# A change to a kernel

A Trainium2 kernel in raw Bass. Each change is traced through the code before it is run; then its result is given, and at the end why.

## The inputs

From the reference program:

~~~python
kernel_name = 'mk_macaron_d2_jaxref_r8_6e0142'
~~~

The reference program's inputs, by name, type and shape:

~~~text
L0_attn_x: float32 [8, 256, 128]
L0_attn_ln_gamma: float32 [128]
L0_attn_ln_beta: float32 [128]
L0_attn_w_qkv: float32 [128, 3072]
L0_attn_w_out: float32 [1024, 128]
L0_attn_b_out: float32 [128]
L0_ffn_ew: float32 [6, 3]
L0_ffn_act_w: float32 [6]
L0_ffn_We: float32 [20, 128, 128]
L0_ffn_be: float32 [20, 128]
L0_ffn_Wq: float32 [6, 128, 128]
L0_ffn_Wk: float32 [6, 128, 128]
L0_ffn_Wv: float32 [6, 128, 128]
L0_ffn_Wo: float32 [6, 128, 128]
L0_ffn_ln_g: float32 [128]
L0_ffn_ln_b: float32 [128]
L1_attn_in_proj_w: float32 [512, 128]
L1_attn_conv1d_w: float32 [256, 1, 4]
L1_attn_conv1d_bias: float32 [256]
L1_attn_x_proj_w: float32 [96, 256]
L1_attn_dt_proj_w: float32 [256, 64]
L1_attn_dt_proj_b: float32 [256]
L1_attn_A_log: float32 [256, 16]
L1_attn_D: float32 [256]
L1_attn_conv1db_w: float32 [256, 1, 4]
L1_attn_conv1db_bias: float32 [256]
L1_attn_x_projb_w: float32 [96, 256]
L1_attn_dt_projb_w: float32 [256, 64]
L1_attn_dt_projb_b: float32 [256]
L1_attn_A_b_log: float32 [256, 16]
L1_attn_D_b: float32 [256]
L1_attn_out_proj_w: float32 [128, 256]
L1_attn_fft_conv_w: float32 [512, 512, 5]
L1_attn_fft_conv_b: float32 [512]
L1_ffn_gate_w: float32 [128, 8]
L1_ffn_w1: float32 [8, 128, 64]
L1_ffn_w2: float32 [8, 64, 128]
L1_ffn_w3: float32 [8, 128, 64]
~~~

## The kernel

This version passes the check below. Parts that the changes do not touch are left out, as marked.

~~~python
from contextlib import ExitStack
import numpy as np
import concourse.bass as bass
from concourse import mybir
F32 = mybir.dt.float32
ALU = mybir.AluOpType
ACT = mybir.ActivationFunctionType
AX = mybir.AxisListType
P = 128
D = 128
B, N = 8, 256
TOK = B * N
TT = TOK // P
NODES = 6
HEADS, DH = 8, 16
# ... lines 16 to 26 left out
class Kernel:
    def __init__(self, nc, d, ctx):
        self.nc, self.d, self.ctx, self.sems = nc, d, ctx, {}
        self.x = self.sb("x", [P, TT, D])
        self.xT = self.sb("xT", [P, TOK])
        self.ident = self.sb("ident", [P, P])
        self.eps = self.sb("eps", [P, 1])
        self.eps6 = self.sb("eps6", [P, 1])
# ... lines 35 to 38 left out
    def sb(self, name, shape, ctx=None, dt=F32):
        return (ctx or self.ctx).enter_context(self.nc.sbuf_tensor(f"sb_{name}", shape, dt))
    def psum(self, name, shape, ctx, dt=F32):
# ... lines 42 to 45 left out
    def sem(self, name, ctx):
        if id(ctx) not in self.sems:
            self.sems[id(ctx)] = []
            ctx.callback(self.clear, id(ctx))
        self.sems[id(ctx)].append(self.nc.alloc_semaphore(name=name))
        return self.sems[id(ctx)][-1]
class Front:
    def __init__(self, k, tag, ctx, banks, y, twice=False, affine=None):
# ... lines 54 to 56 left out
        self.sd_sb = k.sem(f"{tag}_n_sd_sb", ctx)
        self.rs_sb = k.sem(f"{tag}_n_rs_sb", ctx)
        self.y_sb = k.sem(f"{tag}_n_y_sb", ctx)
        self.tp_ps = k.sem(f"{tag}_n_tp_ps", ctx)
        self.xT_sb = k.sem(f"{tag}_n_xT_sb", ctx)
    def root(self):
        k = self.k
        k.nc.scalar.activation(k.sd[:, :], k.mv[:, :, 1], ACT.Sqrt, scale=self.scale, bias=self.eps[:, :]).then_inc(self.sd_sb, 1)
    def invert(self, dve):
        k = self.k
        dve.wait_ge(self.sd_sb, 1)
        k.nc.vector.reciprocal(k.rs[:, :], k.sd[:, :]).then_inc(self.rs_sb, 1)
        dve.wait_ge(self.rs_sb, 1)
# ... lines 70 to 83 left out
    def evacuate(self, act, pair):
# ... lines 85 to 90 left out
        else:
            k.nc.scalar.activation(dst, self.banks[pair], ACT.Copy).then_inc(self.xT_sb, 1)
BF16 = mybir.dt.bfloat16
RUNS = (3, 2, 1)
ROWS = sum(RUNS) * DH
MAXROWS = 3 * HEADS
class FfnWeights:
    def __init__(self, k, ctx):
        self.wq = k.sb("ffn_wq", [P, NODES, D], ctx)
        self.wk = k.sb("ffn_wk", [P, NODES, D], ctx)
        self.wv = k.sb("ffn_wv", [P, NODES, D], ctx)
        self.we = k.sb("ffn_we", [P, NODES, D], ctx)
        self.wo = k.sb("ffn_wo", [P, NODES, D], ctx)
        self.bq = k.sb("ffn_bq", [P, NODES], ctx)
        self.bk = k.sb("ffn_bk", [P, NODES], ctx)
# ... lines 106 to 123 stand in the diff
        beq = k.sb("prep_beq", [P, NODES], ctx)
        ps = k.psum("prep_ps", [P, 8, 512], ctx)
        loaded = k.sem("prep_loaded", ctx)
        scaled = k.sem("prep_scaled", ctx)
        products = k.sem("prep_products", ctx)
        biases = k.sem("prep_biases", ctx)
        kept = k.sem("prep_kept", ctx)
        bv_sb = k.sem("prep_bv_sb", ctx)
# ... lines 132 to 165 stand in the diff
            nc.vector.memset(k.eps[:, :], LN_EPS)
            nc.vector.memset(k.eps6[:, :], FFN_EPS)
            nc.vector.memset(k.eps2[:, :], LN_EPS * LN_EPS)
            dve.wait_ge(x_loaded, 16)
            for t in range(TT):
                nc.vector.bn_stats(stats[:, t, :], k.x[:, t, :]).then_inc(stats_sb, 1)
# ... lines 172 to 178 stand in the diff
            for c in range(NODES):
                dve.wait_ge(products, c + 1)
# ... lines 181 to 188 stand in the diff
            nc.vector.tensor_tensor(w.bq[:, :], pb[:, :, 0], ewq[:, :], ALU.mult)
            nc.vector.tensor_tensor(w.bk[:, :], pb[:, :, 1], ew[:, 1, :], ALU.mult)
            nc.vector.tensor_tensor(beq[:, :], be[:, 0, :], ew[:, 0, :], ALU.mult).then_inc(chain, 1)
            dve.wait_ge(bvo_ps, 1)
            nc.vector.tensor_tensor(bvo[:, :], ps[:, 7, 0:NODES], aw[:, :], ALU.mult).then_inc(chain, 1)
            dve.wait_ge(chain, 2)
            nc.vector.tensor_tensor(w.bo[:, :], bvo[:, :], beq[:, :], ALU.add)
ITEMS = NODES * B
SCORE_LAG, MAX_LAG, EXP_LAG, SUM_LAG, OUT_LAG = 2, 3, 4, 5, 6
TAIL_LAG = OUT_LAG + 1
STACKS = 5
class Item:
    def __init__(self, n):
        self.n = n
        self.c, self.b = divmod(n, B)
# ... lines 204 to 210 stand in the diff
        qf = k.sb(f"{tag}_qf", [P, 2, 2, N], ctx)
        parts = k.sb(f"{tag}_parts", [P, 2, 6, N], ctx, BF16)
        r1 = k.sb(f"{tag}_r1", [P, 2, N], ctx)
        stack = k.sb(f"{tag}_stack", [P, STACKS, 2, HEADS, N], ctx, BF16)
        scr = [nc.dram_tensor(f"{tag}_scr{i}", (6, P, N), BF16).ap() for i in range(2)]
        v = k.sb(f"{tag}_v", [P, 2, 2, HEADS, SLOT], ctx)
        mx = k.sb(f"{tag}_mx", [P, 2, 2, HEADS], ctx)
        nmx = k.sb(f"{tag}_nmx", [P, 2, HEADS], ctx)
        mr = k.sb(f"{tag}_mr", [P, 2, HEADS], ctx)
        mp = k.sb(f"{tag}_mp", [P, 2, 3, HEADS], ctx, BF16)
        mrow = k.sb(f"{tag}_mrow", [MAXROWS, 2, N], ctx, BF16)
# ... lines 222 to 229 left out
        mv6 = k.sb(f"{tag}_mv6", [P, B, 2, 2], ctx)
        sd6 = k.sb(f"{tag}_sd6", [P, B, 2], ctx)
# ... lines 232 to 236 left out
        act_bank = k.psum(f"{tag}_a", [P, 512], ctx)
        mix_bank = k.psum(f"{tag}_d", [P, 512], ctx)
        mrow_ps = act_bank[0:MAXROWS, N:N + N // 2].bitcast(BF16)
# ... lines 240 to 243 left out
        s = {n: k.sem(f"{tag}_{n}", ctx) for n in names}
        graph = ExitStack()
        block = graph.enter_context(nc.Block())
        steps = range(ITEMS + TAIL_LAG)
        front = Front(k, tag, ctx, [t_bank[i // 2][:, i % 2 * 2:i % 2 * 2 + 2, :].rearrange("p a n -> p (a n)") for i in range(B // 2)], ny)
        rooted = {3: range(0, 4), 5: range(4, 6), 6: range(6, 7), 7: range(7, 8)}
        added = {3: (0, 1), 4: (2, 3), 5: (4, 5), 6: (6,), 7: (7,)}
        def ending(step, lag):
            n = step - lag - (ITEMS - B)
            return n if 0 <= n < B else None
        def tokens(t, item):
            return t[:, item.b * N:(item.b + 1) * N]
        @block.sync
# ... lines 257 to 262 stand in the diff
                    sp.wait_ge(s["lo_sb"], f.n + 1)
                    if f.n >= 2:
                        sp.wait_ge(s["stack0"], 16 * len(RUNS) * (f.n - 1))
                        sp.wait_ge(s["stack1"], 16 * len(RUNS) * (f.n - 1))
                    sp.dma_start(out.rearrange("t p n -> p t n"), parts[:, f.two, :, :]).then_inc(s["scr_in"], 16)
                    sp.wait_ge(s["scr_in"], 16 * (f.n + 1))
                    for g in range(NG):
                        if f.n >= STACKS:
                            sp.wait_ge(s["st_ps"], 4 * (f.n - STACKS) + 2 * g + 2)
                        row = 0
                        for n in RUNS:
                            src = bass.AP(out.tensor, g * GROUP * N,
                                          [[HEADS * N, n * DH], [(6 - n) * P * N, 2], [N, GROUP], [1, N]])
                            sp.dma_start(stack[row:row + n * DH, f.n % STACKS, :, g * GROUP:(g + 1) * GROUP, :], src)\
                                .then_inc(s[f"stack{g}"], 16)
                            row += n * DH
        @block.tensor
        def _(pe):
            def scores(a, j):
                g, half, pair = j // 4, j // 2 % 2, j % 2
                if j % 4 == 0:
                    pe.wait_ge(s[f"stack{g}"], 16 * len(RUNS) * (a.n + 1))
                if a.n * 8 + j >= 2:
                    pe.wait_ge(s["mx_sb"], a.n * 8 + j - 1)
                if j == 1 and ending(a.n + SCORE_LAG, TAIL_LAG) is not None:
                    pe.wait_ge(s["ty_sb"], ending(a.n + SCORE_LAG, TAIL_LAG) + 1)
# ... lines 289 to 293 left out
            def scores_t(e, i):
                g, half = divmod(i, 2)
                if i == 0:
                    pe.wait_ge(s["m_in"], 16 * (e.n + 1))
# ... lines 298 to 303 left out
                for h in range(GROUP):
                    last = nc.tensor.matmul(t_bank[i % 2][:, h, :],
                                            stack[:, e.n % STACKS, 1, g * GROUP + h, half * P:(half + 1) * P],
                                            stack[:, e.n % STACKS, 0, g * GROUP + h, :], start=True, stop=True)
                last.then_inc(s["st_ps"], 1)
            def queries(f):
# ... lines 310 to 315 left out
                elif f.n:
                    pe.wait_ge(s["qf_sb"], f.n)
                src = node_sources(f.c)[0]
                for i, wt in enumerate((w.wq, w.wk)):
# ... lines 320 to 344 stand in the diff
                        last = nc.tensor.matmul(act_bank[:, half * P:(half + 1) * P],
                                                x[:, e.b * N + half * P:e.b * N + (half + 1) * P], w.wv[:, e.c, :],
                                                start=True, stop=True)
                    last.then_inc(s["v_ps"], 1)
            def context(u):
                e, m = (Item(x) if x < ITEMS else None for x in (u.n + 1, u.n + 2))
                pe.wait_ge(s["pt_sb"], u.n * 4 + 4)
                if e:
                    pe.wait_ge(s["v_sb"], e.n + 1)
                    if m:
                        pe.wait_ge(s["mrow_sb"], m.n + 1)
                elif u.n:
# ... lines 357 to 364 left out
                last.then_inc(s["ctx_ps"], 1)
            def context_tok(o):
                pe.wait_ge(s["cs_sb"], o.n + 1)
# ... lines 368 to 376 left out
            def context_back(o):
# ... lines 378 to 381 left out
                last.then_inc(s["cb_ps"], 1)
            def output(o):
# ... lines 384 to 389 left out
                nc.tensor.matmul(mix_bank[:, 0:N], w.wo[:, o.c, :], cf[:, :], start=False, stop=True).then_inc(s["out_ps"], 1)
            def tail(r):
                pe.wait_ge(s["node_sb"], ITEMS - B + r + 1)
                pe.wait_ge(s["mx_sb"], 8 * min(ITEMS, ITEMS - B + r + TAIL_LAG - SCORE_LAG))
# ... lines 394 to 401 left out
            for step in steps:
# ... lines 403 to 406 left out
                if ending(step, TAIL_LAG) is not None:
                    tail(ending(step, TAIL_LAG))
# ... lines 409 to 413 left out
                    scores(a, 0)
                if e:
                    scores_t(e, 0)
                if a:
# ... lines 418 to 425 stand in the diff
                    queries(f)
                if a:
                    scores(a, 2)
                if e:
# ... lines 430 to 448 left out
        def _(act):
            def exponent(e, i):
                g, half = divmod(i, 2)
                act.wait_ge(s["st_ps"], e.n * 4 + i + 1)
                if e.n >= 2 and i == 0:
                    act.wait_ge(s["ctx_ps"], e.n - 1)
                nc.scalar.activation(pt[:, e.two, g, half, :, :], t_bank[i % 2][:, :, :], ACT.Exp).then_inc(s["pt_sb"], 1)
            front.root()
            front.evacuate(act, 0)
            for step in steps:
                f, m, e = ffn_item(step, 0), ffn_item(step, MAX_LAG), ffn_item(step, EXP_LAG)
                u, o = ffn_item(step, SUM_LAG), ffn_item(step, OUT_LAG)
                if o:
                    act.wait_ge(s["ctx_ps"], o.n + 1)
                    if o.n:
                        act.wait_ge(s["ct_ps"], o.n)
                    nc.scalar.activation(cs[:, :, :].rearrange("p g n -> p (g n)"), act_bank[:, :], ACT.Copy)\
                        .then_inc(s["cs_sb"], 1)
                if u:
# ... lines 468 to 480 stand in the diff
                        act.wait_ge(s["out_ps"], o.n)
                    nc.scalar.activation(cf[:, :], act_bank[:, 0:N], ACT.Copy).then_inc(s["cf_sb"], 1)
                if f:
                    act.wait_ge(s["qk_ps"], f.n + 1)
                    if f.n >= 2:
                        act.wait_ge(s["r1_sb"], f.n - 1)
                    for i, bias in enumerate((w.bq, w.bk)):
# ... lines 488 to 493 stand in the diff
                        act.wait_ge(s["st_ps"], 4 * (m.n - STACKS) + 4)
                    else:
                        act.wait_ge(s["rows_set"], m.n + 1)
# ... lines 497 to 517 stand in the diff
                if step < 2:
                    for pair in range(1 + step, 2 + 2 * step):
                        front.evacuate(act, pair)
        @block.vector
        def _(dve):
            def row_max(a, j):
                g, half, pair = j // 4, j // 2 % 2, j % 2
                dve.wait_ge(s["s_ps"], a.n * 8 + j + 1)
                if a.n >= 2 and j == 0:
                    dve.wait_ge(s["nmx_sb"], a.n - 1)
                head = g * GROUP + pair * 2
                nc.vector.tensor_reduce(mx[:, a.two, half, head:head + 2], s_bank[j % 2][:, :, :], AX.X, ALU.max)\
                    .then_inc(s["mx_sb"], 1)
            def normalize(o):
                dve.wait_ge(s["ct_ps"], o.n + 1)
                ct = mix_bank[:, :].rearrange("p (g a h e) -> p g a h e", g=NG, a=2, h=GROUP)
                nc.vector.reciprocal(rsum[:, :, :, :], ct[:, :, :, :, SUMROW]).then_inc(s["rsum_sb"], 1)
                dve.wait_ge(s["rsum_sb"], o.n + 1)
                if o.n:
                    dve.wait_ge(s["cb_ps"], o.n)
                for half in range(2):
                    last = nc.vector.tensor_tensor(
                        cn[:, half, :, :, :], ct[:, :, half, :, 0:DH],
                        rsum[:, :, half, :].rearrange("p g (h o) -> p g h o", o=1).broadcast_to([P, NG, GROUP, DH]),
                        ALU.mult)
                last.then_inc(s["cn_sb"], 1)
            def center(r):
# ... lines 545 to 550 left out
                last.then_inc(s["mv6_sb"], 1)
                dve.wait_ge(s["mv6_sb"], r + 1)
# ... lines 553 to 557 left out
            def add(r):
                dve.wait_ge(s["sd6_sb"], r + 1)
                nc.vector.reciprocal(rs6[:, r, :], sd6[:, r, :]).then_inc(s["rs6_sb"], 1)
# ... lines 561 to 563 left out
                for t in (2 * r, 2 * r + 1):
                    nc.vector.scalar_tensor_tensor(k.x[:, t, :], ty[:, r, t % 2, :], rs6[:, r, t % 2:t % 2 + 1], k.x[:, t, :],
                                                   ALU.mult, ALU.add).then_inc(s["x_sb"], 1)
                for t in (2 * r, 2 * r + 1):
                    dve.wait_ge(s["x_sb"], t + 1)
                    nc.vector.bn_stats(stx[:, r % 2, t % 2, :], k.x[:, t, :]).then_inc(s["stx_sb"], 1)
                for t in (2 * r, 2 * r + 1):
# ... lines 571 to 585 stand in the diff
                if ending(step, TAIL_LAG) is not None:
                    center(ending(step, TAIL_LAG))
                if o:
                    normalize(o)
                for j in range(8):
                    if a:
                        row_max(a, j)
                    if o and j == 4:
# ... lines 594 to 601 stand in the diff
        def _(pool):
            def negate(m):
                pool.wait_ge(s["mx_sb"], m.n * 8 + 8)
                if m.n:
                    pool.wait_ge(s["mp_sb"], m.n)
                nc.gpsimd.tensor_scalar(nmx[:, :, :], mx[:, m.two, :, :], -1.0, None, ALU.mult).then_inc(s["nmx_sb"], 1)
                pool.wait_ge(s["nmx_sb"], m.n + 1)
                if m.n:
                    pool.wait_ge(s["m_ps"], m.n)
                nc.gpsimd.tensor_copy(mp[:, :, 0, :], nmx[:, :, :]).then_inc(s["m1_sb"], 1)
                pool.wait_ge(s["m1_sb"], m.n + 1)
                nc.gpsimd.tensor_tensor(mr[:, :, :], nmx[:, :, :], mp[:, :, 0, :], ALU.subtract).then_inc(s["mr_sb"], 1)
                pool.wait_ge(s["mr_sb"], m.n + 1)
                nc.gpsimd.tensor_copy(mp[:, :, 1, :], mr[:, :, :]).then_inc(s["m2_sb"], 1)
                pool.wait_ge(s["m2_sb"], m.n + 1)
                nc.gpsimd.tensor_tensor(mp[:, :, 2, :], mr[:, :, :], mp[:, :, 1, :], ALU.subtract).then_inc(s["mp_sb"], 1)
            def split(f):
# ... lines 619 to 621 left out
                nc.gpsimd.tensor_copy(parts[:, f.two, 0:6:5, :], qf[:, f.two, :, :]).then_inc(s["hi_sb"], 1)
# ... lines 623 to 628 left out
                nc.gpsimd.tensor_copy(parts[:, f.two, 1:5:3, :], r1[:, :, :]).then_inc(s["mid_sb"], 1)
# ... lines 630 to 632 left out
            nc.gpsimd.memset(v[:, :, :, :, SUMROW:SLOT], 0.0).then_inc(s["v_zero"], 1)
            pool.wait_ge(s["v_zero"], 1)
            nc.gpsimd.memset(v[:, :, :, :, SUMROW:SUMROW + 1], 1.0).then_inc(s["v_zero"], 1)
            for step in steps:
# ... lines 637 to 641 left out
                if step == ITEMS - B:
                    pool.wait_ge(s["gb_in"], 16)
                    nc.gpsimd.tensor_scalar(gb[:, :, :], gb[:, :, :], 0.5, None, ALU.mult).then_inc(s["gb_sb"], 1)
                    pool.wait_ge(s["gb_sb"], 1)
                if ITEMS - B <= step < ITEMS:
                    xs = k.x[:, 2 * (step - ITEMS + B):2 * (step - ITEMS + B) + 2, :]
                    nc.gpsimd.tensor_tensor(xs, xs, gb[:, 1:2, :].broadcast_to([P, 2, D]), ALU.add).then_inc(s["xb_sb"], 1)
        graph.close()
HA, DA = 16, 64
QUADS = HA // 4
HALF = DA // 2
UNITS_A = B * QUADS
SOFT_LAG, TURN_LAG, PROJ_LAG = 2, 3, 4
# ... lines 655 to 659 left out
        self.two = n % 2
def attn_unit(step, lag):
    return Unit(step - lag) if 0 <= step - lag < UNITS_A else None
class AttnWeights:
    def __init__(self, k, ctx):
        self.wqk = k.sb("at_wqk", [P, 4, QUADS, P], ctx)
        self.wv = k.sb("at_wv", [P, HA * DA], ctx)
        self.wo = k.sb("at_wo", [P, HA // 2, D], ctx)
        self.rope = k.sb("at_rope", [P, 2, N], ctx)
        self.bo = k.sb("at_bo", [P, D], ctx)
        self.gb = k.sb("at_gb", [P, 2], ctx)
        self.loads = [(self.wqk, "wqk"), (self.wv, "wv1"), (self.wo, "wout"), (self.rope, "rope"), (self.gb, "at_gb")]
        self.loaded = k.sem("at_loaded", ctx)
def attn_phase(k, a):
    nc, d = k.nc, k.d
    wqk, wv, wo, rope, bo = a.wqk, a.wv, a.wo, a.rope, a.bo
    with ExitStack() as ctx:
# ... lines 677 to 679 left out
        mx = k.sb("at_mx", [P, 2, 8], ctx)
# ... lines 681 to 688 left out
        sc = [k.psum(f"at_sc{h}", [P, 2, N], ctx) for h in range(4)]
# ... lines 690 to 694 left out
        s = {n: k.sem(f"at_{n}", ctx) for n in names}
# ... lines 696 to 701 left out
        def _(pe):
# ... lines 703 to 711 left out
            def values(f, o):
                if o:
                    pe.wait_ge(s["x_sb"], o.n + 1)
                elif f.n:
                    pe.wait_ge(s["v_sb"], f.n)
# ... lines 717 to 719 left out
                last.then_inc(s["v_ps"], 1)
            def scores(m):
# ... lines 722 to 726 left out
                for qh in range(2):
                    for half in range(2):
                        for h in range(4):
                            rows = slice(h * HALF, (h + 1) * HALF)
# ... lines 731 to 743 left out
            def context(t):
# ... lines 745 to 747 left out
                if f:
                    pe.wait_ge(s["v_sb"], f.n + 1)
# ... lines 750 to 767 left out
            pe.wait_ge(a.loaded, 16 * (len(a.loads) + 1))
# ... lines 769 to 792 left out
        def _(dve):
            def rotate(f, which):
                dve.wait_ge(s["proj_ps"], 2 * f.n + which + 1)
                if f.n:
                    dve.wait_ge(s["rot_sb"], 4 * f.n - 2 + 2 * which)
                for i in range(2):
# ... lines 799 to 812 stand in the diff
                dve.wait_ge(s["pr_sb"], 4 * m.n + 2 * pair + 2)
                nc.vector.reciprocal(rinv[:, m.two, 4 * pair:4 * pair + 4], rsum[:, m.two, 4 * pair:4 * pair + 4])\
                    .then_inc(s["rinv_sb"], 1)
            def normalize(m):
                dve.wait_ge(s["rinv_sb"], 2 * m.n + 1)
                for i in range(4):
                    last = nc.vector.tensor_scalar(pr[:, m.two, i, :], pr[:, m.two, i, :], rinv[:, m.two, i:i + 1],
                                                   None, ALU.mult)
                last.then_inc(s["pn01_sb"], 1)
            def add(o):
# ... lines 823 to 825 left out
                else:
                    dve.wait_ge(s["bias"], 1)
# ... lines 828 to 830 left out
            def moments(b):
                dve.wait_ge(s["x_sb"], QUADS * (b + 1))
                for i in range(2):
                    nc.vector.bn_stats(stx[:, b % 2, i, :], k.x[:, 2 * b + i, :]).then_inc(s["stx_sb"], 1)
                for i in range(2):
                    dve.wait_ge(s["stx_sb"], 2 * b + i + 1)
                    nc.vector.bn_aggr(k.mv[:, 2 * b + i, :], stx[:, b % 2, i, :])
            front.invert(dve)
            for b in range(2):
                front.center(dve, b)
            dve.wait_ge(a.loaded, 16 * (len(a.loads) + 1))
            for step in steps:
# ... lines 843 to 869 stand in the diff
                pool.wait_ge(s["rope_sb"], 2 * f.n + which + 1)
                if f.n >= 2:
                    pool.wait_ge(s["sc_ps"], f.n - 1)
                nc.gpsimd.tensor_tensor(rot[:, f.two, which, 0, :], turned[:, which, 0, 0, :], turned[:, which, 1, 1, :],
                                        ALU.subtract).then_inc(s["rot_sb"], 1)
                nc.gpsimd.tensor_tensor(rot[:, f.two, which, 1, :], turned[:, which, 0, 1, :], turned[:, which, 1, 0, :],
                                        ALU.add).then_inc(s["rot_sb"], 1)
            def normalize(m):
                pool.wait_ge(s["rinv_sb"], 2 * m.n + 2)
                for i in range(4, 8):
                    last = nc.gpsimd.tensor_scalar(pr[:, m.two, i, :], pr[:, m.two, i, :], rinv[:, m.two, i:i + 1],
                                                   None, ALU.mult)
                last.then_inc(s["pn23_sb"], 1)
            for step in steps:
# ... lines 884 to 890 left out
                if step == 0:
                    pool.wait_ge(front.y_sb, B)
                    nc.gpsimd.tensor_tensor(k.x[:, :, :], k.x[:, :, :],
                                            bo[:, :].rearrange("p (o d) -> p o d", o=1).broadcast_to([P, TT, D]), ALU.add)\
                        .then_inc(s["bias"], 1)
        @block.scalar
        def _(act):
            def evacuate(t, h):
# ... lines 899 to 901 left out
                nc.scalar.activation(pt[:, h, :, :], tp[h % 2][:, :, :], ACT.Copy).then_inc(s["pt_sb"], 1)
            def context(o):
# ... lines 904 to 906 left out
                nc.scalar.activation(cx[:, o.two, :, :], vc[:, :, :], ACT.Copy).then_inc(s["cx_sb"], 1)
            def exponent(m, h):
# ... lines 909 to 911 left out
                for i in (2 * h, 2 * h + 1):
                    last = nc.scalar.activation(pr[:, m.two, i, :], sc[h][:, i % 2, :], ACT.Exp, scale=scale,
                                                bias=nmx[:, m.two, i:i + 1], accum_out=rsum[:, m.two, i:i + 1])
                last.then_inc(s["pr_sb"], 1)
            act.wait_ge(a.loaded, 16 * (len(a.loads) + 1))
            front.root()
            front.evacuate(act, 0)
            for step in steps:
# ... lines 920 to 933 left out
                if f:
                    act.wait_ge(s["v_ps"], f.n + 1)
                    if f.n >= VBUFS:
                        act.wait_ge(s["cx_ps"], f.n - VBUFS + 1)
                    nc.scalar.activation(v[:, f.n % VBUFS, :, :, :],
                                         vc[:, :, :].rearrange("p a (h e) -> p a h e", h=4), ACT.Copy).then_inc(s["v_sb"], 1)
# ... lines 940 to 945 left out
def moe_phase(k, tag, following=None):
# ... lines 947 to 949 left out
    with ExitStack() as ctx:
# ... lines 951 to 955 left out
        mx = k.sb(f"{tag}_mx", [P, TT], ctx)
# ... lines 957 to 974 left out
        s = {n: k.sem(f"{tag}_{n}", ctx) for n in names}
        block = ctx.enter_context(nc.Block())
        loads = [(wg, "gate_w"), (w1, "w1"), (w3, "w3"), (w2, "w2")]
# ... lines 978 to 986 left out
        def _(sp):
            for t, n in loads:
                sp.dma_start(t[tuple([slice(None)] * len(t.shape))], d[n]).then_inc(s["loaded"], 16)
            if following:
                for t, n in following.loads:
                    sp.dma_start(t[tuple([slice(None)] * len(t.shape))], d[n]).then_inc(following.loaded, 16)
                sp.dma_start(following.wc[:, :, :, :], d["cvr"].partition_broadcast(P)).then_inc(following.loaded, 16)
        @block.tensor
        def _(pe):
            for b in range(B):
                front.turn(pe, b)
            pe.wait_ge(s["loaded"], 16 * len(loads))
# ... lines 999 to 1021 left out
            def two(pair):
# ... lines 1023 to 1038 left out
        def _(pool):
# ... lines 1040 to 1044 left out
            def multiply(t, p):
# ... lines 1046 to 1048 left out
                nc.gpsimd.tensor_tensor(h[:, p, :], u1[:, p, :], u3[:, p, :], ALU.mult).then_inc(s["h_sb"], 1)
            def two(pair):
# ... lines 1051 to 1063 left out
        def _(act):
# ... lines 1065 to 1069 left out
            def step(t, p):
# ... lines 1071 to 1073 left out
                nc.scalar.activation(hT[:, p, :, :], tp[p][:, :, :], ACT.Copy).then_inc(s["hT_sb"], 1)
            schedule(act, step)
        @block.vector
        def _(dve):
# ... lines 1078 to 1103 left out
            def finish(t, p):
# ... lines 1105 to 1107 left out
                nc.vector.scalar_tensor_tensor(xs, yv, 0.5, xs, ALU.mult, ALU.add).then_inc(s["x_sb"], 1)
# ... lines 1109 to 1122 left out
            def two(pair):
# ... lines 1124 to 1181 left out
        self.loads = [(self.win, "win"), (self.cvb, "cvb"), (self.xpw, "xpw"), (self.dtw, "dtw"), (self.dtb, "dtb"),
                      (self.an, "alog"), (self.dp, "dp"), (self.wop, "wop"), (self.pick, "pick"), (self.fa, "fa"),
                      (self.gm, "gm"), (self.gi, "gi"), (self.cw, "cw"), (self.cb, "cb")]
        self.loaded = k.sem("mb_loaded", ctx)
def mamba_phase(k, w):
# ... lines 1187 to 1189 left out
    with ExitStack() as ctx:
# ... lines 1191 to 1416 left out
        def _(act):
            def front(f, slot):
# ... lines 1419 to 1425 left out
                elif slot in (2, 4):
# ... lines 1427 to 1430 left out
                    nc.scalar.activation(bcf[:, :], w_bank[:, 0, :], ACT.Copy).then_inc(s["bcf_sb"], 1)
                    nc.scalar.activation(dts[:, :], w_bank[:, 1, :], ACT.Copy).then_inc(s["dts_sb"], 1)
# ... lines 1433 to 1442 left out
            def softplus(f):
# ... lines 1444 to 1449 left out
                nc.scalar.activation(e[:, :, :, :], e[:, :, :, :], ACT.Ln, bias=1.0).then_inc(s["ln_sb"], 1)
# ... lines 1451 to 1462 left out
            def frequency(m, slot):
                seen = m.b * FREQ
                if slot == 0:
                    for c in range(DC):
                        act.wait_ge(s["f_ps"], seen + 2 + c)
                        nc.scalar.activation(yk[:, c, :], f_bank[(1 + c) % 2][:, :], ACT.Copy).then_inc(s["f_sb"], 1)
# ... lines 1469 to 1494 left out
            def step(f, m, o):
# ... lines 1496 to 1498 left out
                if o:
                    act.wait_ge(s["sq2_sb"], o.b + 1)
                    nc.scalar.activation(vv[:, :, :], vv[:, :, :], ACT.Sqrt).then_inc(s["v_sb"], 1)
                for slot in range(UNITS):
# ... lines 1503 to 1512 left out
                    if o and slot == 0:
                        act.wait_ge(s["zo_sb"], o.b + 1)
                        act.wait_ge(s["v_sb"], o.b + 1)
# ... lines 1516 to 1518 left out
                    if o and slot == 2:
                        act.wait_ge(s["mv_sb"], DC * (o.b + 1))
                        nc.scalar.activation(sd[:, :], mv[:, :, 1], ACT.Sqrt, bias=k.eps[:, :]).then_inc(s["sd_sb"], 1)
                    if o and slot == 3:
                        act.wait_ge(s["nm_sb"], o.b + 1)
                        for c in range(DC):
                            last = nc.scalar.activation(vv[:, c, :], vv[:, c, :], ACT.Identity, scale=rs[:, c:c + 1],
                                                        bias=nm[:, c:c + 1])
# ... lines 1527 to 1538 left out
            act.wait_ge(w.loaded, LOADS)
# ... lines 1540 to 1544 left out
        def _(dve):
# ... lines 1546 to 1572 left out
            def scan(m, un):
# ... lines 1574 to 1585 left out
                for c in range(DC):
                    flat = hb[:, c, :, :].rearrange("p i n -> p (i n)")
                    dve.wait_ge(s["dbu_sb"], DC * (n - 1) + c + 1)
                    nc.vector.tensor_tensor_scan(flat, da[:, un % 2, c, :, :].rearrange("p i n -> p (i n)"), flat, 0.0,
                                                 ALU.mult, ALU.add).then_inc(s["scan_sb"], 1)
                dve.wait_ge(s["c_ps"], n)
                for c in range(DC):
                    dve.wait_ge(s["scan_sb"], DC * (n - 1) + c + 1)
                    nc.vector.tensor_tensor(hb[:, c, :, :], hb[:, c, :, :], c_bank[:, :, :], ALU.mult).then_inc(s["hc_sb"], 1)
# ... lines 1595 to 1603 left out
            def energy(o):
                dve.wait_ge(s["f_sb"], FREQ * (o.b + 1))
                nc.vector.scalar_tensor_tensor(vv[:, :, :], sq[:, :, 0:N], 1.0, sq[:, :, N:2 * N], ALU.mult, ALU.add).then_inc(s["sq2_sb"], 1)
            def strengths(o):
                n = o.b + 1
                nc.vector.tensor_reduce(zm[:, :], sz[:, o.parity, :, :], AX.X, ALU.max).then_inc(s["zmax"], 1)
                dve.wait_ge(s["zmax"], n)
                since(dve, "vz_sb", n - 1)
                nc.vector.scalar_tensor_tensor(zo[:, :], zm[:, :], -1.0, zm[:, :], ALU.mult, ALU.max).then_inc(s["zo_sb"], 1)
# ... lines 1613 to 1627 left out
            def moments(o):
                n = o.b + 1
                yf = ys[:, o.parity, :, :]
                dve.wait_ge(s["st_sb"], DC * n)
                for c in range(DC):
                    nc.vector.bn_aggr(mv[:, c, :], st[:, c, :]).then_inc(s["mv_sb"], 1)
            def combine(o):
# ... lines 1635 to 1640 left out
                nc.vector.scalar_tensor_tensor(nm[:, :], mv[:, :, 0], -1.0, rs[:, :], ALU.mult, ALU.mult).then_inc(s["nm_sb"], 1)
# ... lines 1642 to 1689 left out
            dve.wait_ge(w.loaded, LOADS)
# ... lines 1691 to 1699 left out
            nc.vector.tensor_scalar(an[:, :, :, :], an[:, :, :, :], -1.0, None, ALU.mult).then_inc(s["consts"], 1)
# ... lines 1701 to 1728 left out
def store_phase(k):
    nc = k.nc
    with ExitStack() as ctx:
        stored = k.sem("stored", ctx)
        block = ctx.enter_context(nc.Block())
        @block.sync
        def _(sp):
            sp.dma_start(k.d["out"], k.x[:, :, :]).then_inc(stored, 16)
            sp.wait_ge(stored, 16)
def program(nc, d):
    with ExitStack() as ctx:
        k = Kernel(nc, d, ctx)
        with ExitStack() as ffn_ctx:
# ... lines 1742 to 1749 stand in the diff
            mw = MambaWeights(k, mamba_ctx)
            moe_phase(k, "m3", mw)
            mamba_phase(k, mw)
        moe_phase(k, "m5")
        store_phase(k)
def layout(i):
    f = np.float32
    a = {n: np.asarray(v) for n, v in i.items()}
    x = a["L0_attn_x"].reshape(TT, P, D).transpose(1, 0, 2)
    edges = np.array([node_sources(c)[1] for c in range(NODES)])
    we = a["L0_ffn_We"][edges]
    def by_dim(w):
        return w.reshape(NODES, D, HEADS, DH).transpose(1, 0, 3, 2).reshape(D, NODES, D)
# ... lines 1763 to 1768 left out
    rows = lambda m: m.reshape(-1, P, m.shape[1]).transpose(1, 0, 2)
# ... lines 1770 to 1772 left out
    def both(forward, backward):
        v = np.stack([m[forward], m[backward]])
        return v.reshape(2, DC, P, *v.shape[2:]).transpose(2, 0, 1, *range(3, v.ndim + 1))
    xpw = np.zeros((P, 2, DC, 2, P), f)
    for r, n in enumerate(("x_proj_w", "x_projb_w")):
        wt = m[n].T.reshape(DC, P, DT_RANK + 2 * STATE).transpose(1, 0, 2)
        for i in range(3):
            xpw[:, r, :, 0, i * 2 * STATE:(i + 1) * 2 * STATE] = wt[:, :, DT_RANK:]
        xpw[:, r, :, 1, :DT_RANK] = wt[:, :, :DT_RANK]
    dtw = np.zeros((P, 2, CH_I), f)
    dtw[:DT_RANK] = np.stack([m["dt_proj_w"].T, m["dt_projb_w"].T], 1)
    w13 = {n: a[f"L1_ffn_{n}"].transpose(1, 0, 2).reshape(D, EXPERTS * HID) for n in ("w1", "w3")}
# ... lines 1785 to 1799 stand in the diff
        "wv1": wqkv[:, 2].reshape(D, HA * DA),
        "wout": a["L0_attn_w_out"].reshape(HA // 2, P, D).transpose(1, 0, 2),
        "b_out": a["L0_attn_b_out"],
        "rope": rope,
        "win": a["L1_attn_in_proj_w"].T,
        "cvr": np.stack([m["conv1d_w"][:, 0].T, m["conv1db_w"][:, 0].T]),
# ... lines 1806 to 1836 left out
~~~

## The check

Each version is built for the chip and then run in the instruction-level simulator with its race detector on. The run must end, and the outputs must be finite and agree with the reference within bounds. A version can fail by a data race, a semaphore race, a deadlock, NaN or inf, wrong values, a read of memory that it has not written, or a refusal by the build. The simulator fills memory that was never written with NaN and refuses most reads of bytes that still belong to an earlier tile. The race detector takes semaphore waits and drains, with what follows from them, as order. Queue order serves between TensorE's matmuls and transposes, except in the row-tile case below; on another engine it does not order a compute instruction's write after an earlier compute instruction's read, whatever the distance. It also counts as data races, when nothing orders them, two engines on one PSUM bank and 32-partition quadrant, reads included; two matmuls from different row tiles of one tiling mode into one bank and quadrant; and two Pool instructions in which different Q7 cores both read or both write the same 16 partitions, the cores being counted from each operand's start partition. A wait on an engine's compute instruction covers its earlier compute instructions. Most reads of SBUF or PSUM bytes last written under another tensor's name are refused, padding included.

## Change 1, to the kernel above

~~~diff
--- before.py
+++ after.py
@@ -106,18 +106,14 @@
         self.bo = k.sb("ffn_bo", [P, NODES], ctx)
         self.identb = k.sb("ffn_identb", [P, P], ctx, BF16)
         self.hot = k.sb("ffn_hot", [P, HEADS], ctx)
-def ffn_prepare(k, w, a):
+def ffn_prepare(k, w):
     nc, d = k.nc, k.d
     with ExitStack() as ctx:
-        weT = k.sb("prep_weT", [P, 3, NODES, D], ctx)
-        wq = k.sb("prep_wq", [P, NODES, D], ctx)
-        wk = k.sb("prep_wk", [P, NODES, D], ctx)
-        wv = k.sb("prep_wv", [P, NODES, D], ctx)
-        wo = k.sb("prep_wo", [P, NODES, D], ctx)
-        we = k.sb("prep_we", [P, NODES, D], ctx)
-        be = k.sb("prep_be", [P, 3, NODES], ctx)
-        ew = k.sb("prep_ew", [P, 3, NODES], ctx)
-        aw = k.sb("prep_aw", [P, NODES], ctx)
+        wn = k.sb("prep_wn", [P, NODES, 8, D], ctx)
+        vec = k.sb("prep_vec", [P, 7 * NODES], ctx)
+        be = vec[:, 0:3 * NODES].rearrange("p (a c) -> p a c", a=3)
+        ew = vec[:, 3 * NODES:6 * NODES].rearrange("p (a c) -> p a c", a=3)
+        aw = vec[:, 6 * NODES:7 * NODES]
         ewq = k.sb("prep_ewq", [P, NODES], ctx)
         bv = k.sb("prep_bv", [P, NODES], ctx)
         bvo = k.sb("prep_bvo", [P, NODES], ctx)
@@ -132,34 +128,34 @@
         bvo_ps = k.sem("prep_bvo_ps", ctx)
         chain = k.sem("prep_chain", ctx)
         x_loaded = k.sem("prep_x_loaded", ctx)
+        vec_loaded = k.sem("prep_vec_loaded", ctx)
         stats_sb = k.sem("prep_stats_sb", ctx)
         stats = k.sb("prep_stats", [P, TT, 6], ctx)
         block = ctx.enter_context(nc.Block())
-        loads = [(weT, "weT"), (wq, "wq"), (wk, "wk"), (wv, "wv"), (wo, "wo"), (we, "weq"),
-                 (be, "be"), (ew, "ew"), (aw, "aw"), (w.hot, "hot")]
         @block.sync
         def _(sp):
-            sp.dma_start(k.x[:, :, :], d["x"]).then_inc(x_loaded, 16)
-            for t, n in loads:
-                sp.dma_start(t[tuple([slice(None)] * len(t.shape))], d[n]).then_inc(loaded, 16)
-            sp.dma_start(k.ident[:, :], d["ident"]).then_inc(loaded, 16)
-            for t, n in a.loads:
-                sp.dma_start(t[tuple([slice(None)] * len(t.shape))], d[n]).then_inc(a.loaded, 16)
-            sp.dma_start(a.bo[:, :], d["b_out"].partition_broadcast(P)).then_inc(a.loaded, 16)
+            for c in range(NODES):
+                sp.dma_start(wn[:, c, :, :], d["wn"][:, c, :, :]).then_inc(loaded, 16)
+                if c == 0:
+                    sp.dma_start(k.x[:, :, :], d["x"]).then_inc(x_loaded, 16)
+                    sp.dma_start(vec[:, :], d["vec"]).then_inc(vec_loaded, 16)
+                    sp.dma_start(k.ident[:, :], d["ident"]).then_inc(vec_loaded, 16)
+                    sp.dma_start(w.hot[:, :], d["hot"]).then_inc(vec_loaded, 16)
         @block.tensor
         def _(pe):
-            pe.wait_ge(loaded, 16 * (len(loads) + 1))
             for c in range(NODES):
-                for i, t in enumerate((wq, wk, wv)):
-                    last = nc.tensor.matmul(ps[:, c, i * D:(i + 1) * D], weT[:, i, c, :], t[:, c, :], start=True, stop=True)
+                pe.wait_ge(loaded, 16 * (c + 1))
+                for i in range(3):
+                    last = nc.tensor.matmul(ps[:, c, i * D:(i + 1) * D], wn[:, c, i, :], wn[:, c, 3 + i, :], start=True, stop=True)
                 last.then_inc(products, 1)
-            for c in range(NODES):
-                for i, t in enumerate((wq, wk, wv)):
-                    last = nc.tensor.matmul(ps[:, 6, 4 * c + i:4 * c + i + 1], t[:, c, :], be[:, i, c:c + 1], start=True, stop=True)
+                if c == 0:
+                    pe.wait_ge(vec_loaded, 48)
+                for i in range(3):
+                    last = nc.tensor.matmul(ps[:, 6, 4 * c + i:4 * c + i + 1], wn[:, c, 3 + i, :], be[:, i, c:c + 1], start=True, stop=True)
             last.then_inc(biases, 1)
             pe.wait_ge(bv_sb, 1)
             for c in range(NODES):
-                last = nc.tensor.matmul(ps[:, 7, c:c + 1], wo[:, c, :], bv[:, c:c + 1], start=True, stop=True)
+                last = nc.tensor.matmul(ps[:, 7, c:c + 1], wn[:, c, 6, :], bv[:, c:c + 1], start=True, stop=True)
             last.then_inc(bvo_ps, 1)
         @block.vector
         def _(dve):
@@ -172,7 +168,7 @@
             for t in range(TT):
                 dve.wait_ge(stats_sb, t + 1)
                 nc.vector.bn_aggr(k.mv[:, t, :], stats[:, t, :])
-            dve.wait_ge(loaded, 16 * (len(loads) + 1))
+            dve.wait_ge(vec_loaded, 48)
             nc.vector.tensor_scalar(ewq[:, :], ew[:, 0, :], float(DH) ** -0.5, None, ALU.mult).then_inc(scaled, 1)
             nc.vector.tensor_copy(w.identb[:, :], k.ident[:, :])
             dve.wait_ge(scaled, 1)
@@ -181,8 +177,8 @@
                 nc.vector.tensor_scalar(w.wq[:, c, :], ps[:, c, 0:D], ewq[:, c:c + 1], None, ALU.mult)
                 nc.vector.tensor_scalar(w.wk[:, c, :], ps[:, c, D:2 * D], ew[:, 1, c:c + 1], None, ALU.mult)
                 nc.vector.tensor_scalar(w.wv[:, c, :], ps[:, c, 2 * D:3 * D], ew[:, 2, c:c + 1], None, ALU.mult)
-                nc.vector.tensor_scalar(w.we[:, c, :], we[:, c, :], ew[:, 0, c:c + 1], None, ALU.mult)
-                nc.vector.tensor_scalar(w.wo[:, c, :], wo[:, c, :], aw[:, c:c + 1], None, ALU.mult)
+                nc.vector.tensor_scalar(w.we[:, c, :], wn[:, c, 7, :], ew[:, 0, c:c + 1], None, ALU.mult)
+                nc.vector.tensor_scalar(w.wo[:, c, :], wn[:, c, 6, :], aw[:, c:c + 1], None, ALU.mult)
             dve.wait_ge(biases, 1)
             pb = ps[:, 6, 0:4 * NODES].rearrange("p (c e) -> p c e", e=4)
             nc.vector.tensor_tensor(bv[:, :], pb[:, :, 2], ew[:, 2, :], ALU.mult).then_inc(bv_sb, 1)
@@ -204,7 +200,7 @@
         self.two = n % 2
 def ffn_item(step, lag):
     return Item(step - lag) if 0 <= step - lag < ITEMS else None
-def ffn_phase(k, w, tag):
+def ffn_phase(k, w, tag, following=None):
     nc, d = k.nc, k.d
     with ExitStack() as ctx:
         nodes = [k.xT] + [k.sb(f"{tag}_node{c}", [P, TOK], ctx) for c in range(NODES)]
@@ -257,6 +253,10 @@
         def _(sp):
             sp.dma_start(gb[:, :, :], d["ln_gb"].partition_broadcast(P)).then_inc(s["gb_in"], 16)
             for step in steps:
+                if following and step == ITEMS // 2:
+                    for t, n in following.loads:
+                        sp.dma_start(t[tuple([slice(None)] * len(t.shape))], d[n]).then_inc(following.loaded, 16)
+                    sp.dma_start(following.bo[:, :], d["b_out"].partition_broadcast(P)).then_inc(following.loaded, 16)
                 f = ffn_item(step, 1)
                 if f:
                     out = scr[f.two]
@@ -320,25 +320,19 @@
                     last = nc.tensor.matmul(mix_bank[:, i * N:(i + 1) * N], wt[:, f.c, :], tokens(nodes[src[i]], f),
                                             start=True, stop=True)
                 last.then_inc(s["qk_ps"], 1)
-            def max_rows(m, e, o):
-                if e and not o:
-                    pe.wait_ge(s["v_sb"], e.n)
-                elif m.n:
-                    pe.wait_ge(s["mrow_sb"], m.n)
-                if o:
-                    pe.wait_ge(s["cs_sb"], o.n + 1)
-                pe.wait_ge(s["mp_sb"], m.n + 1)
-                for half in range(2):
-                    last = nc.tensor.transpose(mrow_ps[:, half * P:(half + 1) * P],
-                                               mp[:, half, :, :].rearrange("p t h -> p (t h)"), w.identb[:, :])
-                last.then_inc(s["m_ps"], 1)
             def values(m, e, o):
                 if o:
                     pe.wait_ge(s["cf_sb"], o.n + 1)
                 elif e:
                     pe.wait_ge(s["v_sb"], e.n)
+                    if m:
+                        pe.wait_ge(s["mrow_sb"], m.n)
                 if m:
-                    pe.wait_ge(s["mrow_sb"], m.n + 1)
+                    pe.wait_ge(s["mp_sb"], m.n + 1)
+                    for half in range(2):
+                        last = nc.tensor.transpose(mrow_ps[:, half * P:(half + 1) * P],
+                                                   mp[:, half, :, :].rearrange("p t h -> p (t h)"), w.identb[:, :])
+                    last.then_inc(s["m_ps"], 1)
                 if e:
                     x = nodes[node_sources(e.c)[0][2]]
                     for half in range(2):
@@ -418,8 +412,6 @@
                     scores(a, 1)
                 if e:
                     scores_t(e, 1)
-                if m:
-                    max_rows(m, e, o)
                 if o:
                     context_back(o)
                 if f and step >= EXP_LAG:
@@ -468,13 +460,6 @@
                     exponent(u, 3)
                 if e:
                     exponent(e, 0)
-                if m:
-                    act.wait_ge(s["m_ps"], m.n + 1)
-                    if o:
-                        act.wait_ge(s["cb_ps"], o.n + 1)
-                    if m.n >= 2:
-                        act.wait_ge(s["m_in"], 16 * (m.n - 1))
-                    nc.scalar.activation(mrow[:, m.two, :], mrow_ps, ACT.Copy).then_inc(s["mrow_sb"], 1)
                 if o:
                     act.wait_ge(s["cb_ps"], o.n + 1)
                     if o.n:
@@ -488,6 +473,28 @@
                         last = nc.scalar.activation(qf[:, f.two, i, :], mix_bank[:, i * N:(i + 1) * N], ACT.Identity,
                                                     bias=bias[:, f.c:f.c + 1])
                     last.then_inc(s["qf_sb"], 1)
+                r = ending(step, TAIL_LAG)
+                if r in rooted:
+                    n = len(rooted[r])
+                    act.wait_ge(s["mv6_sb"], r + 1)
+                    nc.scalar.activation(sd6[:, r + 1 - n:r + 1, :], mv6[:, r + 1 - n:r + 1, :, 1], ACT.Sqrt, bias=k.eps6[:, :])\
+                        .then_inc(s["sd6_sb"], n)
+                if m:
+                    act.wait_ge(s["m_ps"], m.n + 1)
+                    if e:
+                        act.wait_ge(s["v_ps"], e.n + 1)
+                    if m.n >= 2:
+                        act.wait_ge(s["m_in"], 16 * (m.n - 1))
+                    nc.scalar.activation(mrow[:, m.two, :], mrow_ps, ACT.Copy).then_inc(s["mrow_sb"], 1)
+                if e:
+                    act.wait_ge(s["v_ps"], e.n + 1)
+                    if e.n >= 2:
+                        act.wait_ge(s["ctx_ps"], e.n - 1)
+                    else:
+                        act.wait_ge(s["v_zero"], 2)
+                    nc.scalar.activation(v[:, e.two, :, :, 0:DH],
+                                         act_bank[:, 0:N].rearrange("p (a h e) -> p a h e", a=2, h=HEADS),
+                                         ACT.Copy).then_inc(s["v_sb"], 1)
                 if m:
                     act.wait_ge(s["mrow_sb"], m.n + 1)
                     if m.n >= STACKS:
@@ -497,21 +504,6 @@
                     nc.scalar.dma_start(stack[ROWS:ROWS + MAXROWS, m.n % STACKS, 0, :, :],
                                         mrow[:, m.two, :].rearrange("p (o n) -> p o n", o=1).broadcast_to([MAXROWS, HEADS, N]))\
                         .then_inc(s["m_in"], 16)
-                r = ending(step, TAIL_LAG)
-                if r in rooted:
-                    n = len(rooted[r])
-                    act.wait_ge(s["mv6_sb"], r + 1)
-                    nc.scalar.activation(sd6[:, r + 1 - n:r + 1, :], mv6[:, r + 1 - n:r + 1, :, 1], ACT.Sqrt, bias=k.eps6[:, :])\
-                        .then_inc(s["sd6_sb"], n)
-                if e:
-                    act.wait_ge(s["v_ps"], e.n + 1)
-                    if e.n >= 2:
-                        act.wait_ge(s["ctx_ps"], e.n - 1)
-                    else:
-                        act.wait_ge(s["v_zero"], 2)
-                    nc.scalar.activation(v[:, e.two, :, :, 0:DH],
-                                         act_bank[:, 0:N].rearrange("p (a h e) -> p a h e", a=2, h=HEADS),
-                                         ACT.Copy).then_inc(s["v_sb"], 1)
                 if e:
                     exponent(e, 1)
                     exponent(e, 2)
@@ -571,15 +563,14 @@
                     dve.wait_ge(s["stx_sb"], t + 1)
                     nc.vector.bn_aggr(k.mv[:, t, :], stx[:, r % 2, t % 2, :])
             def rows(p):
-                nc.vector.memset(stack[ROWS:P, p, :, :, :], 0.0).then_inc(s["rows_set"], 1)
-                dve.wait_ge(s["rows_set"], p + 1)
+                nc.vector.memset(stack[ROWS:P, p, 0, :, :], 0.0).then_inc(s["rows_set"], 1)
                 nc.vector.tensor_copy(stack[ROWS:P, p, 1, :, :],
                                       w.hot[ROWS:P, :].rearrange("p (h o) -> p h o", o=1).broadcast_to([P - ROWS, HEADS, N]))\
                     .then_inc(s["hot_set"], 1)
             front.invert(dve)
             for b in range(B):
                 front.center(dve, b)
-            for p in range(3):
+            for p in range(2):
                 rows(p)
             for step in steps:
                 a, o = ffn_item(step, SCORE_LAG), ffn_item(step, OUT_LAG)
@@ -594,8 +585,8 @@
                         dve.wait_ge(s["out_ps"], o.n + 1)
                         nc.vector.tensor_scalar(tokens(nodes[o.c + 1], o), mix_bank[:, 0:N], w.bo[:, o.c:o.c + 1], None,
                                                 ALU.add).then_inc(s["node_sb"], 1)
-                if a and a.n + 3 < STACKS:
-                    rows(a.n + 3)
+                if a and a.n + 2 < STACKS:
+                    rows(a.n + 2)
                 for r in added.get(ending(step, TAIL_LAG), ()):
                     add(r)
         @block.gpsimd
@@ -799,14 +790,12 @@
                     last = nc.vector.tensor_tensor(turned[:, which, i, :, :], proj[:, :, :],
                                                    rope[:, i:i + 1, :].broadcast_to([P, 2, N]), ALU.mult)
                 last.then_inc(s["rope_sb"], 1)
-            def row_max(m, pair):
-                if pair == 0:
+            def row_max(m, h):
+                if h == 0:
                     dve.wait_ge(s["sc_ps"], m.n + 1)
-                for h in (2 * pair, 2 * pair + 1):
-                    last = nc.vector.tensor_reduce(mx[:, m.two, 2 * h:2 * h + 2], sc[h][:, :, :], AX.X, ALU.max)
-                last.then_inc(s["mx_sb"], 1)
+                nc.vector.tensor_reduce(mx[:, m.two, 2 * h:2 * h + 2], sc[h][:, :, :], AX.X, ALU.max).then_inc(s["mx_sb"], 1)
             def negate(m, pair):
-                dve.wait_ge(s["mx_sb"], 2 * m.n + pair + 1)
+                dve.wait_ge(s["mx_sb"], 4 * m.n + 2 * pair + 2)
                 nc.vector.tensor_scalar(nmx[:, m.two, 4 * pair:4 * pair + 4], mx[:, m.two, 4 * pair:4 * pair + 4], -scale,
                                         None, ALU.mult).then_inc(s["nmx_sb"], 1)
             def invert(m, pair):
@@ -843,27 +832,27 @@
                 f, m, o = attn_unit(step, 0), attn_unit(step, SOFT_LAG), attn_unit(step, PROJ_LAG)
                 if m:
                     row_max(m, 0)
+                    row_max(m, 1)
                     negate(m, 0)
-                    row_max(m, 1)
+                    row_max(m, 2)
                 if o:
                     add(o)
-                z = attn_unit(step, PROJ_LAG + 1)
-                if z and z.p == QUADS - 1:
-                    moments(z.b)
-                if m:
-                    negate(m, 1)
                 if f:
                     rotate(f, 0)
                 if m:
+                    row_max(m, 3)
+                    negate(m, 1)
                     invert(m, 0)
+                    normalize(m)
+                    invert(m, 1)
                 if f:
                     rotate(f, 1)
                 if step == 0:
                     for b in range(2, B):
                         front.center(dve, b)
-                if m:
-                    invert(m, 1)
-                    normalize(m)
+                z = attn_unit(step, PROJ_LAG + 1)
+                if z and z.p == QUADS - 1:
+                    moments(z.b)
         @block.gpsimd
         def _(pool):
             def rotate(f, which):
@@ -1742,8 +1731,8 @@
             w = FfnWeights(k, ffn_ctx)
             with ExitStack() as attn_ctx:
                 a = AttnWeights(k, attn_ctx)
-                ffn_prepare(k, w, a)
-                ffn_phase(k, w, "f0")
+                ffn_prepare(k, w)
+                ffn_phase(k, w, "f0", a)
                 attn_phase(k, a)
             ffn_phase(k, w, "f2")
         with ExitStack() as mamba_ctx:
@@ -1785,15 +1774,11 @@
     return {
         "x": x,
         "ident": np.eye(P, dtype=f),
-        "weT": we.transpose(3, 1, 0, 2),
-        "weq": we[:, 0].transpose(1, 0, 2),
-        "wq": by_dim(a["L0_ffn_Wq"]),
-        "wk": by_dim(a["L0_ffn_Wk"]),
-        "wv": a["L0_ffn_Wv"].transpose(1, 0, 2),
-        "wo": a["L0_ffn_Wo"].transpose(1, 0, 2),
-        "be": a["L0_ffn_be"][edges].transpose(2, 1, 0),
-        "ew": np.broadcast_to(a["L0_ffn_ew"].T, (P, 3, NODES)),
-        "aw": np.broadcast_to(a["L0_ffn_act_w"], (P, NODES)),
+        "wn": np.concatenate([we.transpose(3, 0, 1, 2),
+                              np.stack([by_dim(a["L0_ffn_Wq"]), by_dim(a["L0_ffn_Wk"]), a["L0_ffn_Wv"].transpose(1, 0, 2),
+                                        a["L0_ffn_Wo"].transpose(1, 0, 2), we[:, 0].transpose(1, 0, 2)], 2)], 2),
+        "vec": np.concatenate([a["L0_ffn_be"][edges].transpose(2, 1, 0), np.broadcast_to(a["L0_ffn_ew"].T, (P, 3, NODES)),
+                               np.broadcast_to(a["L0_ffn_act_w"], (P, 1, NODES))], 1).reshape(P, 7 * NODES),
         "hot": ((slot >= ROWS) & (slot < ROWS + MAXROWS) & ((slot - ROWS) % HEADS == np.arange(HEADS))).astype(f),
         "at_gb": np.stack([a["L0_attn_ln_gamma"], a["L0_attn_ln_beta"]], 1),
         "wqk": wqkv[:, :2].transpose(0, 1, 4, 2, 3, 5).reshape(D, 4, QUADS, P),
~~~

### Trace

1. Hunks, in diff order.
 - Prepare buffers: five weight tensors and `weT` become `wn` [P,6,8,128]; `be`, `ew`, `aw` become views of `vec` [P,42].
 - Prepare body: loads split over `loaded` (one DMA per node) and `vec_loaded` (three DMAs); bias matmuls move into the product loop; DVE waits `vec_loaded`; reads move to `wn` 6 and 7.
 - `ffn_phase` gains `following`; SP issues the attention loads at step 24.
 - PE: `max_rows` merges into `values`. ACT: the `mrow` copy moves behind root, and root and the `v` copy move ahead of the m DMA.
 - DVE `rows`: memset of index 0 only, one wait fewer, prefill 2 instead of 3.
 - Attention DVE: `mx_sb` counts 4 per unit; the step order changes.
 - Callers and host layout follow.

2. Layout. `we.transpose(3,0,1,2)` gives (·, node, 3, ·), against the old (·, 3, node, ·). The stack on axis 2 gives (·, node, 5, ·) in the order q, k, v, o, weq. So indices 0-2 are `weT`, 3-5 are q/k/v, 6 is wo and 7 is weq, as the matmuls and DVE lines use them. `vec` is 3+3+1 rows of 6 = 42 columns, matching slices 0:18, 18:36 and 36:42. Space: `wn` is 6·8·128·4 = 24576 bytes; the removed `weT` plus five tensors was 9216 + 15360 = 24576. No growth worth summing.

3. Prepare semaphores. `vec_loaded` gets vec, ident and hot: 48, and both waits ask for 48. DVE reads `wn[:, c, 7, :]` after `dve.wait_ge(products, c + 1)`, and PE gave that after `loaded` 16(c+1), so the order is transitive. The bv products read wn 6 after `bv_sb`, which follows everything.

4. Can `pe.wait_ge(loaded, 16 * (c + 1))` be met by different increments? Six DMAs on SP share `loaded` with nothing between them. The Trainium skill's DMA page warns that a later DMA's early completions may fill the count. On silicon this is a real weakness.
 Whether the check counts it can be tested against the unchanged `stack0` lines. Item n+1's DMAs are issued after waits on `lo_sb`, on `stack0` for items up to n-1, and on its own `scr_in`. PE's `scores` for item n waits `16 * len(RUNS) * (a.n + 1)` at step n+2, while queries(n+1) ran in PE step n+1. Item n+1's DMAs can be outstanding on `stack0` before PE passes that wait. The check accepts that, so it appears to take one issuing queue's increments in order; under that reading the six loads are met in order too. This remains a residual risk, not a finding.

5. Prepare PSUM. Products write banks 0..5 and biases write bank 6 at columns 4c+i, each with start=True and no accumulation, so cleared bits do no harm. DVE reads bank c only after `products` c+1, and PE does not return to it. Bank 6 is read after `biases`.

6. Attention loads. `a` is allocated before both phases, so the bytes are its own. Five loads and `bo` give 96, and the consumers wait `16 * (len(a.loads) + 1)` = 96. Pool reads `bo` after `front.y_sb` B; centers 2..7 come after DVE's wait on `a.loaded`, so that read is ordered. No other reader exists in f0.

7. `act_bank` after the merge. Step 3 (m=0, no e, no o): transposes wait only for `mp_sb` 1 and the bank is free of earlier items; ACT waits `m_ps` 1. Step 4 (m=1, e=0): PE waits `v_sb` 0 and `mrow_sb` 1, so ACT's read of item 0 is done. Step 5 (m=2, e=1): `v_sb` 1 and `mrow_sb` 2. Then context(0) waits `v_sb` 2 and `mrow_sb` 3.
 Step 6 on: `cf_sb` o.n+1, and the previous context already waited for `v_sb` and `mrow_sb`. Does ACT read the bank while PE writes v? `act.wait_ge(s["v_ps"], e.n + 1)` precedes the `mrow` copy, so the bank is quiet. The dropped `cb_ps` wait is covered: context_back precedes values on PE, and whenever both m and o exist e does too. Tail: with o alone there is no m and no transpose.

8. Does the merge deadlock? `values` needs `mp_sb` m+1, from Pool's negate, which needs `mx_sb` 8m+8 from the previous step. ACT's `cf` and `qf` come before `mrow` and need `cb_ps` and `qk_ps`, given by PE ahead of values at steps ≥ 4. Root needs `mv6_sb` from DVE's center at the step's start, fed by PE's tail near its own start. `exponent(e, 1)` already followed `v`, so PE's later scores_t gains no new edge. No cycle shows.

9. `rows`. The memset writes index 0 and the copy writes index 1: disjoint bytes, so the dropped wait protected nothing now. ROWS = 96, so partitions 96-127 are fully set; hot supplies zeros past 120. Slots 0 and 1 are prefilled, and a.n = 0, 1, 2 set 2, 3, 4. Slot 2 is set in step 2; the m DMA for item 2 is in step 5 and waits `rows_set` 3. Counts and order hold. PE sees the memset through `rows_set`, the DMA and `m_in`; its `hot_set` wait is in left-out lines, with an unchanged count.

10. Attention `mx_sb`. Four increments per unit; negate(0) waits 4n+2, after h = 0, 1, and negate(1) waits 4n+4. The only other possible waiters are in left-out lines. DVE reads sc[2] while ACT's exponents read sc[0] and sc[1]: each sc[h] is 2·256·4 = 2 KiB, its own bank.
 `normalize` waits `rinv_sb` 2n+1, given by invert(0) just before it; Pool still waits 2n+2. mx reuse two units later follows `sc_ps`.

11. Does `rotate(f, 0)` ahead of negate(1) close a cycle? It waits `proj_ps` and the previous unit's `rot_sb`. It would only if PE held project(f) behind exponents 2 and 3 of the same m. PE's step order is left out, so nothing printed shows such a hold. `moments` waits on `x_sb` from adds already issued and on its own `stx_sb`, and moving it last keeps its count.

12. Weighing. No certain fault was met. The riskiest new access is PE's transposes and v matmuls sharing `act_bank` with ACT's `mrow` copy; `act.wait_ge(s["v_ps"], e.n + 1)` and context's `mrow_sb` wait close it. The shared `loaded` counter and the unprinted attention PE order are the remaining doubts. The forecast is a pass.

Verdict before the run: it passes the check (chance of passing: 71 in 100).

### Result

The version failed with a semaphore race.

~~~text
SemaphoreRace: PE (I-65) waits for semaphore $101 prep_loaded >= 16, which can be met by SP (I-52) (incremented it to 16) and also by SP (I-60) (incremented it to 80): on hardware the wait may pass after either.
~~~

## Trying a fix

Step 4 names this weakness, then wrongly leaves it as a residual risk. SP I-52, node 0's load, counts 16 on `prep_loaded`; I-60, node 4's, counts 80. Neither is ordered against PE I-65's wait or the other. Each load needs its own semaphore, which keeps the per-node overlap.

~~~diff
--- before.py
+++ after.py
@@ -120,5 +120,5 @@
         beq = k.sb("prep_beq", [P, NODES], ctx)
         ps = k.psum("prep_ps", [P, 8, 512], ctx)
-        loaded = k.sem("prep_loaded", ctx)
+        loaded = [k.sem(f"prep_loaded{c}", ctx) for c in range(NODES)]
         scaled = k.sem("prep_scaled", ctx)
         products = k.sem("prep_products", ctx)
@@ -136,5 +136,5 @@
         def _(sp):
             for c in range(NODES):
-                sp.dma_start(wn[:, c, :, :], d["wn"][:, c, :, :]).then_inc(loaded, 16)
+                sp.dma_start(wn[:, c, :, :], d["wn"][:, c, :, :]).then_inc(loaded[c], 16)
                 if c == 0:
                     sp.dma_start(k.x[:, :, :], d["x"]).then_inc(x_loaded, 16)
@@ -145,5 +145,5 @@
         def _(pe):
             for c in range(NODES):
-                pe.wait_ge(loaded, 16 * (c + 1))
+                pe.wait_ge(loaded[c], 16)
                 for i in range(3):
                     last = nc.tensor.matmul(ps[:, c, i * D:(i + 1) * D], wn[:, c, i, :], wn[:, c, 3 + i, :], start=True, stop=True)
~~~

Each of the six semaphores now has one DMA, whose full count is 16, so no other load can meet its wait. DVE still inherits the order through `products`. The `vec_loaded` and attention counts are waited for in full. Five more semaphores live only in the prepare context. The remaining risk is a fault hidden in the merged `values` or in the attention order, whose PE side is left out. Chance of passing: 82 in 100.

The patched version passed the check.

The pass confirms the cause and that no further fault the check can see lay behind it; the patched version was not run on a chip. The patch cures the fault: each of the six loads is counted alone, and no load waits for another. It gives up no overlap and no part of the change, only five more semaphores during prepare. `vec_loaded` and `following.loaded` are waited for at their full totals and need no mending.

## Why change 1 failed

A partial count proves a given load only if later increments are ordered after the wait or after the increments it counts. Issue order alone gives neither: by the Trainium skill's DMA page, a DMA posts its 16 as up to 16 separate increments. Before the change, PE and DVE each waited once for the total. A chip can be harmed: that page reports stale reads where two DMAs in flight share a semaphore, so PE could multiply weights that have not landed.

The trace in hindsight. Step 4 went wrong. It raised the right question about `pe.wait_ge(loaded, 16 * (c + 1))`, cited the page's warning, then closed it by inferring from the `stack0` lines that the check takes one queue's increments in order.

That comparison fails. Before item n+2's DMAs, SP waits for `stack0` at `16 * len(RUNS) * (f.n - 1)`, which is the count that PE's wait for item n asks for. Those increments are therefore ordered after the ones that PE's wait counts, and at most item n+1's increments can run beside it. Item n+1's `queries` come a step earlier and are not held back. The trace did not show that the passing wait resembles six loads that nothing separates. SP there also waits on `lo_sb` and `scr_in` per item; the prepare loop has no wait at all. The page's sentence that completion is not FIFO per issuing engine decided the case.

Step 3 leaned on the same counter for "after `loaded` 16(c+1)", so its transitive order for the bytes of nodes 0 to 4 did not hold in the failing version (node 5's wait asks for the full total of 96); it holds for all six in the patched version, where DVE still relies on `products`. `vec_loaded` at 48 is a full total and stands. Step 12 demoted the fault to a doubt.

To carry over. Where a wait asks for a partial count of a semaphore that several DMAs raise, as when a change splits one wait for their total, check that something orders each later DMA's increments after the earlier wait, or after the increments which that wait counts; one issuing queue does not order their completions.
